# A change to a kernel

A Trainium2 kernel in raw Bass. Each change is traced through the code before it is run; then its result is given, and at the end why.

## The reference

~~~python
import numpy as np
import jax
import jax.numpy as jnp
def _softmax(x, axis=-1):
    return jax.nn.softmax(x, axis=axis)
def _gelu(x):
    return jax.nn.gelu(x, approximate=True)
def _silu(x):
    return jax.nn.silu(x)
def _sigmoid(x):
    return jax.nn.sigmoid(x)
def _layernorm(x, axis=-1, eps=1e-05):
    m = jnp.mean(x, axis=axis, keepdims=True)
    v = jnp.var(x, axis=axis, keepdims=True)
    return (x - m) / jnp.sqrt(v + eps)
def _scatter_add(tgt, idx, src, axis=0):
    return tgt.at[idx].add(src)
def _segment_sum(src, seg, n):
    return jax.ops.segment_sum(src, seg, n)
kernel_name = 'mk_adj_resnorm_d1_adj_r2_32e0d1'
def setup_inputs(seed: int=0):
    np.random.seed(seed)
    _w = jnp.asarray
    def _rec_inputs():
        import jax
        import jax.numpy as jnp
        _gk = jax.random.key(seed)
        x = -8.776e-05 + 1 * jax.random.normal(jax.random.fold_in(_gk, 1), (8192, 128), jnp.float32)
        _a = jax.random.bernoulli(jax.random.fold_in(_gk, 2), 0.000244141, (8192, 8192))
        _a = jnp.logical_or(_a, jnp.eye(8192, dtype=bool))
        _af = _a.astype(jnp.float32)
        _af = _af * jax.random.uniform(jax.random.fold_in(_gk, 3), (8192, 8192), jnp.float32, 0.05, 1)
        adj = _af
        return (x, adj)
    x, adj = _rec_inputs()
    def _L0_gnn_setup():
        import jax, jax.numpy as jnp
        import numpy as np
        N = 10000
        D = 128
        F = 128
        K = F // 8
        key = jax.random.key(seed)
        k1, k2, k3, k4, k5 = jax.random.split(key, 5)
        h = jax.random.normal(k1, (N, D), dtype=jnp.float32)
        adj = jax.random.uniform(k2, (N, N), dtype=jnp.float32)
        W1 = jax.random.normal(k3, (D, K), dtype=jnp.float32) * 0.05
        W2 = jax.random.normal(k4, (K, D, F), dtype=jnp.float32) * 0.05
        b = jax.random.normal(k5, (K, F), dtype=jnp.float32) * 0.05
        return {'h': h, 'adj': adj, 'W1': W1, 'W2': W2, 'b': b}
    _L0_gnn_all = _L0_gnn_setup()
    _L0_gnn_in = {k: v for k, v in _L0_gnn_all.items() if k in ('W1', 'W2', 'b')}
    del _L0_gnn_all
    return {'x': x, 'adj': adj, 'L0_gnn_W1': _L0_gnn_in['W1'], 'L0_gnn_W2': _L0_gnn_in['W2'], 'L0_gnn_b': _L0_gnn_in['b']}
def reference(x, adj, L0_gnn_W1, L0_gnn_W2, L0_gnn_b):
    import jax
    import jax.numpy as jnp
    def _L0_gnn_ref(h, adj, W1, W2, b):
        import jax, jax.numpy as jnp
        import numpy as np
        N = 10000
        D = 128
        F = 128
        K = F // 8
        node = h @ W1
        hw = jnp.einsum('nc,kcf->nkf', h, W2)
        x = jnp.einsum('nk,nkf->nf', node, hw)
        x = adj @ x
        x = x + node @ b
        return jax.nn.relu(x)
    x = _layernorm(x + _L0_gnn_ref(x, adj, L0_gnn_W1, L0_gnn_W2, L0_gnn_b), axis=-1)
    return x
_drawn_inputs = setup_inputs
def setup_inputs(seed=0):
    import zlib
    import numpy as np
    out = dict(_drawn_inputs(seed))
    spreads = {}
    factors = {}
    for name, (base, spread) in spreads.items():
        noise = np.random.default_rng([zlib.crc32(name.encode()), seed]).standard_normal(out[name].shape)
        drawn = base * np.exp(spread * noise) if base else spread * noise
        out[name] = jnp.asarray(drawn.astype(out[name].dtype))
    for name, factor in factors.items():
        out[name] = (out[name] * factor).astype(out[name].dtype)
    return out
~~~

## The kernel

This version passes the check below. Lines that stand in the diff are not repeated here, as marked.

~~~python
from contextlib import ExitStack
import concourse.bass as bass
from concourse import mybir
F32 = mybir.dt.float32
F32R = mybir.dt.float32r
BF16 = mybir.dt.bfloat16
ALU = mybir.AluOpType
ACT = mybir.ActivationFunctionType
P = 128
ROWS = 512
QT = ROWS // P
HT = 4
CHUNKS = (8, 16, 16, 24)
AR = 5
RING = 6
ACCS = 3
XR = 2
XH = 3
XS = 3
NR = 5
SQ = 32
SCRATCH = 1024
# ... lines 23 to 33 stand in the diff
    KA = K // 2
    KV = K - KA
    TILES = sum(CHUNKS)
    HALVES = TILES // HT
    PAIRS = TILES * NB // 2
    QUADS = PAIRS // 2
    LASTC = len(CHUNKS) - 1
    UNITS = len(CHUNKS) * NB
    LAST = UNITS - NB
    STEPS = 2 * TILES + 4
    END = NB - 1
    assert F == P and KB == 4 and KA == 8 and KV == 8 and TILES * P == NB * ROWS and 2 * K == SQ
    base = [sum(CHUNKS[:c]) for c in range(len(CHUNKS))]
    first = []
    where = []
    for c, size in enumerate(CHUNKS):
        for blk in range(NB):
            first.append(len(where))
            where += [(c, blk, base[c] + 2 * n) for n in range(size // 2)]
    first.append(PAIRS)
    chunk_end = [first[NB * (c + 1)] for c in range(len(CHUNKS))]
    def pos(j):
        if j < EARLY:
            return 2 * (j - LEAD)
        return 2 * (EARLY - LEAD) + 13 * (j - EARLY) // 4
    def taken(j):
        return pos(j) + min(BEHIND, 3 + max(0, pos(j) + 6) // 24)
    def burst_at(tile):
        return taken(2 * tile + 5)
    step_at = {pos(j): j for j in range(STEPS)}
    taken_at = {taken(j): j for j in range(STEPS)}
    burst_of = {burst_at(t): t for t in range(TILES)}
    START = pos(0)
    assert len(taken_at) == STEPS
    def drain_at(u):
        for x in range(first[u + 1] + 4, first[u + 1] + 8):
            if x in burst_of and u >= NB:
                return x
        return first[u + 1] + 5
    drain_of = {drain_at(u): u for u in range(UNITS)}
    assert len(step_at) == STEPS and len(burst_of) == TILES and len(drain_of) == UNITS
    def slot(tile):
        return (tile - base[2]) % TILES if tile >= base[2] else tile + CHUNKS[2]
    def x_step(tile):
        return max(2 * tile - 16, tile - HT)
    x_split_at = {x_step(t): t for t in range(2 * HT, TILES)}
    assert len(x_split_at) == TILES - 2 * HT
    def bias_unit(h):
# ... lines 82 to 88 stand in the diff
        def sem(name):
            return ctx.enter_context(nc.semaphore(name))
        def sb(name, shape, dtype=F32):
            return ctx.enter_context(nc.sbuf_tensor(name, shape, dtype))
        a_ring = sb("a_ring", [P, AR, HT, ROWS])
        hi_ring = sb("hi_ring", [P, RING, 2, ROWS], F32R)
        lo_ring = sb("lo_ring", [P, RING, 2, ROWS], F32R)
        acc_sb = sb("acc_sb", [P, NB, ROWS])
        with ExitStack() as early:
            w2_hi = early.enter_context(nc.sbuf_tensor("w2_hi", [P, K, F], F32R))
            w2_lo = early.enter_context(nc.sbuf_tensor("w2_lo", [P, K, F], F32R))
        x_blk = sb("x_blk", [P, XR, QT * F])
        fin = sb("fin", [P, 2, ROWS])
        y_sb = sb("y_sb", [P, 2, QT, F])
        o_sb = sb("o_sb", [P, 2, QT, F])
        mix_hi = sb("mix_hi", [P, CHUNKS[2] + CHUNKS[3], F], F32R)
        mix_lo = sb("mix_lo", [P, CHUNKS[2] + CHUNKS[3], F], F32R)
        mix_raw = sb("mix_raw", [P, 2, F])
        xT = sb("xT", [P, XS, ROWS])
        xT_hi = sb("xT_hi", [P, XH, ROWS], F32R)
        xT_lo = sb("xT_lo", [P, XH, ROWS], F32R)
        scaled = sb("scaled", [P, 2, KA, F])
        w2_home = NB - 1 - K * F // ROWS
        w2_sb = acc_sb[:, w2_home:NB - 1].rearrange("p n (k f) -> p (n k) f", f=F)
# ... lines 113 to 120 stand in the diff
        parts = sb("parts", [P, HT, 2, K])
        ident = sb("ident", [P, P])
        ones = mix_raw[:, 0]
        zeros = sb("zeros", [P, ROWS], BF16)
        eps_sb = sb("eps_sb", [P, 1])
        stats = sb("stats", [P, 2, QT, 6])
        mv = sb("mv", [P, 2, QT, 2])
        std = sb("std", [P, 2, QT])
        rstd = sb("rstd", [P, 2, QT])
        shift = sb("shift", [P, 2, QT])
# ... lines 131 to 140 stand in the diff
        ident_set = sem("ident_set")
        w1_hi_done = sem("w1_hi_done")
        w1_lo_done = sem("w1_lo_done")
        b_hi_done = sem("b_hi_done")
# ... lines 145 to 152 stand in the diff
        node_done = sem("node_done")
        nT_hi_done = sem("nT_hi_done")
        nT_lo_done = sem("nT_lo_done")
        node_turned = sem("node_turned")
        node_ready = sem("node_ready")
        prod_done = sem("prod_done")
        scaled_done = sem("scaled_done")
        folded = sem("folded")
        added = sem("added")
        summed = sem("summed")
# ... lines 163 to 169 stand in the diff
        copied = sem("copied")
        drained = sem("drained")
        b_used = sem("b_used")
        xb_in = [sem(f"xb_in{s}") for s in range(XR)]
        o_turned = sem("o_turned")
        y_done = sem("y_done")
        stats_done = sem("stats_done")
        mv_done = sem("mv_done")
        std_done = sem("std_done")
        rstd_done = sem("rstd_done")
        shift_done = sem("shift_done")
# ... lines 181 to 205 stand in the diff
                return step + 1 + max(0, step - 4)
            step = 2 * tile + q + 2
            return min(step + 1, 2 * TILES) + step - 3
        block = ctx.enter_context(nc.Block())
# ... lines 210 to 219 stand in the diff
                sp.dma_start(a_ring[:, i % AR], adj_d[i]).then_inc(a_in[i % AR], 16)
            def load_rows(e):
                if e >= XR:
                    sp.wait_ge(y_done, e - XR + 1)
# ... lines 224 to 233 stand in the diff
                load_adj(i)
            halves, rows = XS, 0
            for i in range(AR, QUADS):
                x = 2 * (i - AR) + 2
                while halves < HALVES and x >= burst_at(HT * halves - 18) + 3:
                    load_x(halves)
                    halves += 1
                if rows < NB and x >= first[LAST + rows - 1] + 10:
                    load_rows(rows)
                    rows += 1
                load_adj(i)
            assert halves == HALVES and rows == NB
            sp.wait_ge(normed_dve, QT // 2)
            sp.dma_start(out[NB - 1, :, ROWS // 2:], o_sb[:, END % 2, QT // 2:].rearrange("p q f -> p (q f)")
                         ).then_inc(out_stored[END % 2], 16)
            for s in range(2):
                sp.wait_ge(out_stored[s], 16 * (NB // 2 + (s == END % 2)))
        @block.gpsimd
        def _(pool):
            nc.gpsimd.memset(eps_sb[:], EPS)
            nc.gpsimd.memset(ones, 1.0).then_inc(ones_set, 1)
            pool.wait_ge(ones_set, 1)
            nc.gpsimd.affine_select(out=ident[:], in_=ones, compare_op=ALU.is_equal, fill=0.0, base=0,
# ... lines 257 to 270 stand in the diff
                if tile >= 2:
                    pool.wait_ge(added, KV * (tile - 2) + 2)
                nc.gpsimd.tensor_tensor(folded_sum[:, tile % 2], sc[:, 0:2], sc[:, 2:4], ALU.add).then_inc(folded, 1)
            def lo_of_mix(tile):
# ... lines 275 to 287 stand in the diff
                if 0 <= w + 1 < TILES:
                    fold(w + 1)
                if w + 9 < TILES:
                    lo_of_x(w + 9)
                if w >= 1:
                    lo_of_mix(w - 1)
        @block.scalar
        def _(act):
# ... lines 296 to 323 stand in the diff
                if tile >= base[3]:
                    act.wait_ge(used, chunk_end[0] if slot(tile) < slot(base[1]) else chunk_end[1])
                nc.scalar.copy(mix_hi[:, slot(tile)], mix_raw[:, tile % 2]).then_inc(mix_hi_done, 1)
# ... lines 327 to 334 stand in the diff
                if j - 2 in node_of:
                    hi_of_node(node_of[j - 2])
            def hi_part(x):
                i = x // 2
                if x % 2 == 0:
                    act.wait_ge(a_in[i % AR], 16 * (i // AR + 1))
                if x >= RING:
                    act.wait_ge(used, x - RING + 1)
# ... lines 343 to 350 stand in the diff
                nc.scalar.copy(acc_sb[:, u], acc[u % ACCS][:]).then_inc(copied, 1)
            def deviation(e):
                act.wait_ge(mv_done, QT * (e + 1))
                if e >= 2:
                    act.wait_ge(rstd_done, e - 1)
                nc.scalar.activation(std[:, e % 2], mv[:, e % 2, :, 1], ACT.Sqrt, bias=eps_sb[:]).then_inc(std_done, 1)
            def normalise(e):
                act.wait_ge(shift_done, e + 1)
                if e >= 2:
                    act.wait_ge(out_stored[e % 2], 16 * (e // 2))
                for q in range(QT // 2 if e == END else QT):
                    nc.scalar.activation(o_sb[:, e % 2, q], y_sb[:, e % 2, q], ACT.Identity,
                                         scale=rstd[:, e % 2, q:q + 1], bias=shift[:, e % 2, q:q + 1]
                                         ).then_inc(normed, 1)
            def store(e):
                if e == END:
                    act.wait_ge(normed, QT * e + QT // 2)
                    act.dma_start(out[e, :, 0:ROWS // 2], o_sb[:, e % 2, 0:QT // 2].rearrange("p q f -> p (q f)")
                                  ).then_inc(out_stored[e % 2], 16)
# ... lines 370 to 389 stand in the diff
                if x - 3 in burst_of:
                    hi_of_mix(burst_of[x - 3])
                if x in drain_of and drain_of[x] < NB:
                    copy_out(drain_of[x])
                if x - 11 in ends:
                    deviation(ends[x - 11])
                if x - 13 in ends:
                    normalise(ends[x - 13])
                if x - 15 in ends:
                    store(ends[x - 15])
        @block.vector
# ... lines 401 to 420 stand in the diff
                                        ).then_inc(node_turned, 1)
                if h >= 2:
                    dve.wait_ge(scaled_done, KA * HT * (h - 1))
                    dve.wait_ge(added, KV * HT * (h - 1))
                dve.wait_ge(node_turned, P // SQ * (h + 1))
                nc.vector.tensor_tensor(node[:, h % 2], parts[:, :, 0], parts[:, :, 1], ALU.add
# ... lines 427 to 433 stand in the diff
                if q == 2:
                    dve.wait_ge(folded, 2 * (tile + 1))
                    if tile >= 2:
                        dve.wait_ge(summed, tile - 1)
                dve.wait_ge(prod_done, bank_no(tile, q))
                for k in range(KB * q, KB * (q + 1)):
                    n = k - KA
                    if n >= 2:
                        dve.wait_ge(added, KV * tile + n - 1)
                    prior = folded_sum if n < 2 else part
                    nc.vector.scalar_tensor_tensor(
                        out=part[:, par, n % 2], in0=prod[q][:, F * (k % KB):F * (k % KB + 1)],
                        scalar=node[:, h % 2, tile % HT, k:k + 1], in1=prior[:, par, n % 2],
                        op0=ALU.mult, op1=ALU.add).then_inc(added, 1)
            def complete(tile):
                dve.wait_ge(added, KV * (tile + 1))
                if tile >= 2:
                    dve.wait_ge(mix_lo_done, tile - 1)
                else:
                    dve.wait_ge(ident_set, 1)
                nc.vector.tensor_tensor(mix_raw[:, tile % 2], part[:, tile % 2, 0], part[:, tile % 2, 1],
                                        ALU.add).then_inc(summed, 1)
            def drain(u):
                c, blk = divmod(u, NB)
                dve.wait_ge(used, first[u + 1])
                wait_drained(dve, u - NB)
                if c < LASTC:
                    nc.vector.tensor_tensor(acc_sb[:, blk], acc[u % ACCS][:], acc_sb[:, blk],
                                            ALU.add).then_inc(drained, 1)
                    return
                if blk >= 2:
                    dve.wait_ge(o_turned, blk - 1)
                halves = [slice(0, ROWS // 2), slice(ROWS // 2, ROWS)] if blk == END else [slice(0, ROWS)]
                for n in halves:
                    nc.vector.tensor_tensor(fin[:, blk % 2, n], acc[u % ACCS][:, n], acc_sb[:, blk, n], ALU.add
                                            ).then_inc(drained, 1)
            def residual(e):
                dve.wait_ge(o_turned, e + 1)
                dve.wait_ge(xb_in[e % XR], 16 * (e // XR + 1))
                if e >= 2:
                    dve.wait_ge(normed, QT * (e - 1))
                y = y_sb[:, e % 2].rearrange("p q f -> p (q f)")
                if e < END:
                    nc.vector.scalar_tensor_tensor(out=y, in0=turned[e % 2][:], scalar=0.0, in1=x_blk[:, e % XR],
                                                   op0=ALU.max, op1=ALU.add).then_inc(y_done, 1)
                    return
                for half in range(2):
                    n = slice(ROWS // 2 * half, ROWS // 2 * (half + 1))
                    dve.wait_ge(o_turned, e + 1 + half)
                    nc.vector.scalar_tensor_tensor(out=y[:, n], in0=turned[(e + half) % 2][:, n], scalar=0.0,
                                                   in1=x_blk[:, e % XR, n], op0=ALU.max, op1=ALU.add
                                                   ).then_inc(y_done, 1)
            def moments(e):
                dve.wait_ge(y_done, e + 1 + (e == END))
                if e >= 2:
                    dve.wait_ge(mv_done, QT * (e - 1))
                for q in range(QT):
                    nc.vector.bn_stats(stats[:, e % 2, q], y_sb[:, e % 2, q]).then_inc(stats_done, 1)
            def variances(e):
                dve.wait_ge(stats_done, QT * (e + 1))
                if e >= 2:
                    dve.wait_ge(std_done, e - 1)
                    dve.wait_ge(shift_done, e - 1)
                for q in range(QT):
                    nc.vector.bn_aggr(mv[:, e % 2, q], stats[:, e % 2, q]).then_inc(mv_done, 1)
            def scales(e):
                dve.wait_ge(std_done, e + 1)
                if e >= 2:
                    dve.wait_ge(normed, QT * (e - 1))
                nc.vector.reciprocal(rstd[:, e % 2], std[:, e % 2]).then_inc(rstd_done, 1)
                dve.wait_ge(rstd_done, e + 1)
                nc.vector.scalar_tensor_tensor(out=shift[:, e % 2], in0=mv[:, e % 2, :, 0], scalar=-1.0,
                                               in1=rstd[:, e % 2], op0=ALU.mult, op1=ALU.mult).then_inc(shift_done, 1)
            def normalise(e):
                dve.wait_ge(shift_done, e + 1)
                dve.wait_ge(out_stored[e % 2], 16 * (e // 2))
                for q in range(QT // 2, QT):
# ... lines 511 to 543 stand in the diff
                    combine(burst_of[x], 2)
                    combine(burst_of[x], 3)
                if x in drain_of and drain_of[x] >= NB:
                    drain(drain_of[x])
                if x - 9 in ends:
                    residual(ends[x - 9])
                    moments(ends[x - 9])
                    variances(ends[x - 9])
                if x - 11 in ends:
                    scales(ends[x - 11])
            normalise(END)
# ... lines 555 to 563 stand in the diff
                node_pass(h, xT_lo, True)
# ... lines 565 to 578 stand in the diff
                elif 0 < tile:
                    pe.wait_ge(added, KV * (tile - 1) + KB * (q - 1))
                n = slice(P * (tile % HT), P * (tile % HT + 1))
                hi, lo = xT_hi[:, h % XH, n], xT_lo[:, h % XH, n]
                w = slice(KB * q, KB * (q + 1))
                w_hi = w2_hi[:, w].rearrange("p k f -> p (k f)")
                w_lo = w2_lo[:, w].rearrange("p k f -> p (k f)")
                if tile == 0:
                    wait_w2_hi(pe, q)
                nc.tensor.matmul(prod[q][:], hi, w_hi, start=True, stop=False)
                if tile == 0 and q == 0:
                    wait_x_lo(pe, HT)
                    node_pass(0, xT_lo, False).then_inc(node_done, 1)
                nc.tensor.matmul(prod[q][:], lo, w_hi, start=False, stop=False)
# ... lines 593 to 599 stand in the diff
                    products(j // 2, j % 2)
            def step_d(j):
                if j >= 4:
                    products(j // 2 - 2, 2 + j % 2)
                if j in node_of:
                    make_node(node_of[j])
            def pair(x, u):
                c, blk, t = where[x]
                s = x % RING
                sums = acc[u % ACCS][:]
                if blk == 0:
# ... lines 611 to 617 stand in the diff
                    nc.tensor.matmul(sums, mix_hi[:, slot(t + n)], hi_ring[:, s, n], start=False, stop=False)
                pe.wait_ge(lo_done, x + 1)
                for n in range(2):
                    ins = nc.tensor.matmul(sums, mix_hi[:, slot(t + n)], lo_ring[:, s, n], start=False,
                                           stop=(x == first[u + 1] - 1 and n == 1))
                ins.then_inc(used, 1)
            def bias_term(u):
                h = bias_at[u]
                if u == bias_order[0]:
                    pe.wait_ge(b_hi_done, 1)
                    pe.wait_ge(b_lo_done, 2)
                pe.wait_ge(nT_hi_done, h + 1)
                pe.wait_ge(nT_lo_done, h + 1)
                nc.tensor.matmul(acc[u % ACCS][:], b_hl[:], nT[:, h % NR], start=False, stop=False).then_inc(b_used, 1)
            def turn(e):
                wait_drained(pe, LAST + e)
                if e >= 2:
                    pe.wait_ge(y_done, e - 1)
                else:
                    pe.wait_ge(scaled_done, KA * TILES)
                if e == END:
                    pe.wait_ge(y_done, e)
                    for q in range(QT):
                        if q == QT // 2:
                            wait_drained(pe, LAST + e + 1)
                        n = slice(P * q, P * (q + 1))
                        ins = nc.tensor.transpose(turned[(e + 2 * q // QT) % 2][:, n], fin[:, e % 2, n], ident[:])
                        if 2 * q % QT == QT - 2:
                            ins.then_inc(o_turned, 1)
                    return
                if e == 0:
                    pe.wait_ge(ident_set, 1)
                for q in range(QT):
                    ins = nc.tensor.transpose(turned[e % 2][:, P * q:P * (q + 1)], fin[:, e % 2, P * q:P * (q + 1)],
                                              ident[:])
                ins.then_inc(o_turned, 1)
            pe.wait_ge(zeros_set, 1)
# ... lines 655 to 661 stand in the diff
            for x in range(START, PAIRS + 3):
                if 0 <= x < PAIRS:
                    u += x == first[u + 1]
                    pair(x, u)
                if x in step_at:
                    step_a(step_at[x])
                if x - 1 in step_at:
                    step_d(step_at[x - 1])
                if x - 2 in ends:
                    turn(ends[x - 2])
                if x == first[u] + 2 and u in bias_at:
                    bias_term(u)
def kernel(x, adj, L0_gnn_W1, L0_gnn_W2, L0_gnn_b):
    import numpy as np
    import concourse.bacc as bacc
    from concourse.bass_utils import run_bass_kernel_spmd
    N, D = x.shape
    K, _, F = L0_gnn_W2.shape
    NB, QT = N // ROWS, ROWS // P
    nc = bacc.Bacc("TRN2", target_bir_lowering=False, num_devices=1, dynamic_dma_scratch_size=SCRATCH)
    tiles = adj.reshape(NB, ROWS, N // P, P)
# ... lines 683 to 692 stand in the diff
    arrays = {name: np.ascontiguousarray(a) for name, a in arrays.items()}
    ins = [nc.dram_tensor(name, a.shape, mybir.dt.from_np(a.dtype), kind="ExternalInput").ap()
           for name, a in arrays.items()]
    out = nc.dram_tensor("out", [NB, P, QT * F], F32, kind="ExternalOutput").ap()
    graph_norm_kernel(nc, *ins, out)
    got = run_bass_kernel_spmd(nc, [arrays], core_ids=[0]).results[0]["out"]
    return np.ascontiguousarray(got.reshape(NB, P, QT, F).transpose(0, 2, 1, 3).reshape(N, F))
~~~

## The check

Each version is built for the chip and then run in the instruction-level simulator with its race detector on. The run must end, and the outputs must be finite and agree with the reference within bounds. A version can fail by a data race, a semaphore race, a deadlock, NaN or inf, wrong values, a read of memory that it has not written, or a refusal by the build. The simulator fills memory that was never written with NaN and refuses most reads of bytes that still belong to an earlier tile.

## Change 1, to the kernel above

~~~diff
--- before.py
+++ after.py
@@ -23,11 +23,11 @@
 LEAD = 22
 EARLY = 54
 BEHIND = 7
-AHEAD = 1
-WARM = 8
+WARM = 7
+SB = 3
 EPS = 1e-05
-def graph_norm_kernel(nc, xT_d, xrow_d, adj_d, W1, W2, b, out):
-    NB = xT_d.shape[0]
+def graph_norm_kernel(nc, first_d, xT_d, xrow_d, adj_d, W2, b, out):
+    NB = xrow_d.shape[0]
     F = b.shape[1]
     K = 4 * W2.shape[2] // F
     KB = 512 // F
@@ -82,7 +82,7 @@
         return next(u for u in range(h, UNITS, NB) if first[u] >= pos(8 * h - 4) + 4)
     bias_at = {bias_unit(h): h for h in range(HALVES)}
     bias_order = sorted(bias_at)
-    node_of = {max(5, 8 * h - 5): h for h in range(1, HALVES)}
+    node_of = {8 * h - 5: h for h in range(1, HALVES)}
     def bias_count(h):
         return bias_order.index(bias_unit(h)) + 1
     with ExitStack() as ctx:
@@ -113,8 +113,12 @@
         folded_sum = sb("folded_sum", [P, 2, 2, F])
         part = sb("part", [P, 2, 2, F])
         node = sb("node", [P, 2, HT, K])
-        w1_sb = acc_sb[:, NB - 1, 0:P].rearrange("p (i s k) -> p i s k", s=2, k=K)
-        b_sb = acc_sb[:, NB - 1, P:P + F]
+        first_home = w2_home - 1
+        staged = acc_sb[:].rearrange("p n r -> p (n r)")
+        first_sb = staged[:, ROWS * first_home - P:ROWS * (first_home + 1)]
+        w1_sb = first_sb[:, 0:P].rearrange("p (i s k) -> p i s k", s=2, k=K)
+        x0_sb = first_sb[:, P:P + ROWS]
+        b_sb = acc_sb[:, NB - 1, 0:F]
         w1_hl = sb("w1_hl", [P, P // SQ, 2, K], F32R)
         b_hl = sb("b_hl", [P, F], F32R)
         nT = sb("nT", [P, NR, ROWS], F32R)
@@ -131,10 +135,10 @@
         bank = [ctx.enter_context(nc.psum_tensor(f"bank{i}", [P, 512], F32)) for i in range(8)]
         acc = [bank[0], bank[1], bank[6]]
         prod = bank[2:6]
-        node_ps = bank[7]
+        node_bank = [bank[7], bank[1]]
         turned = [bank[2], bank[3]]
         x_in = [sem(f"x_in{h}") for h in range(XS)]
-        w1_in = sem("w1_in")
+        first_in = sem("first_in")
         b_in = sem("b_in")
         w2_in = [sem(f"w2_in{q}") for q in range(4)]
         ones_set = sem("ones_set")
@@ -145,8 +149,10 @@
         b_lo_done = sem("b_lo_done")
         w2_hi_done = sem("w2_hi_done")
         w2_hi_dve = sem("w2_hi_dve")
+        w2_lo_pool = sem("w2_lo_pool")
         zeros_set = sem("zeros_set")
-        x0_lo_done = sem("x0_lo_done")
+        x_hi_dve = sem("x_hi_dve")
+        x_lo_dve = sem("x_lo_dve")
         w2_lo_done = sem("w2_lo_done")
         xT_hi_done = sem("xT_hi_done")
         xT_lo_done = sem("xT_lo_done")
@@ -163,7 +169,6 @@
         mix_hi_done = sem("mix_hi_done")
         mix_lo_done = sem("mix_lo_done")
         a_in = [sem(f"a_in{s}") for s in range(AR)]
-        hi_ahead = sem("hi_ahead")
         hi_done = sem("hi_done")
         lo_done = sem("lo_done")
         used = sem("used")
@@ -181,25 +186,37 @@
         normed = sem("normed")
         normed_dve = sem("normed_dve")
         out_stored = [sem(f"out_stored{s}") for s in range(2)]
-        def wait_hi(engine, x):
-            if x < AHEAD:
-                engine.wait_ge(hi_ahead, x + 1)
-            else:
-                engine.wait_ge(hi_done, x - AHEAD + 1)
+        def node_ps(h):
+            return node_bank[h == 1]
+        def scaled_of(tile):
+            if tile % SB < 2:
+                return scaled[:, tile % SB]
+            return fin[:].rearrange("p s (k f) -> p (s k) f", f=F)
         def wait_drained(engine, u):
             if u < NB:
                 engine.wait_ge(copied, u + 1)
             else:
                 engine.wait_ge(drained, u - NB + 1)
+        def wait_x_hi(engine, tiles):
+            if tiles <= 2 * HT:
+                engine.wait_ge(x_hi_dve, (tiles + HT - 1) // HT)
+            else:
+                engine.wait_ge(xT_hi_done, tiles - 2 * HT)
         def wait_x_lo(engine, tiles):
-            engine.wait_ge(x0_lo_done, 1)
-            if tiles > HT:
-                engine.wait_ge(xT_lo_done, tiles - HT)
+            if tiles <= 2 * HT:
+                engine.wait_ge(x_lo_dve, (tiles + HT - 1) // HT)
+            else:
+                engine.wait_ge(xT_lo_done, tiles - 2 * HT)
         def wait_w2_hi(engine, q):
             if q < 2:
                 engine.wait_ge(w2_hi_done, q + 1)
             else:
                 engine.wait_ge(w2_hi_dve, q - 1)
+        def wait_w2_lo(engine, q):
+            if q < 2:
+                engine.wait_ge(w2_lo_pool, q + 1)
+            else:
+                engine.wait_ge(w2_lo_done, q - 1)
         def bank_no(tile, q):
             if q < 2:
                 step = 2 * tile + q
@@ -210,10 +227,10 @@
         @block.sync
         def _(sp):
             def load_x(h):
-                if h >= XS:
-                    sp.wait_ge(xT_hi_done, HT * (h - XS + 1))
+                if h > XS:
+                    wait_x_hi(sp, HT * (h - XS + 1))
                     wait_x_lo(sp, HT * (h - XS + 1))
-                sp.dma_start(xT[:, h % XS], xT_d[h]).then_inc(x_in[h % XS], 16)
+                sp.dma_start(xT[:, h % XS], xT_d[h - 1]).then_inc(x_in[h % XS], 16)
             def load_adj(i):
                 if i >= AR:
                     sp.wait_ge(lo_done, 2 * (i - AR + 1))
@@ -224,10 +241,11 @@
                 else:
                     sp.wait_ge(prod_done, bank_no(TILES - 1, 3))
                 sp.dma_start(x_blk[:, e % XR], xrow_d[e]).then_inc(xb_in[e % XR], 16)
-            load_x(0)
+            sp.dma_start(first_sb, first_d).then_inc(first_in, 16)
             for q in range(4):
                 sp.dma_start(w2_sb[:, KB * q:KB * (q + 1)], W2[q].rearrange("c (k f) -> c k f", f=F)
                              ).then_inc(w2_in[q], 16)
+            sp.dma_start(b_sb, b).then_inc(b_in, 16)
             for h in range(1, XS):
                 load_x(h)
             for i in range(AR):
@@ -257,14 +275,11 @@
                                     pattern=[[-1, P]], channel_multiplier=1).then_inc(ident_set, 1)
             def lo_of_x(tile):
                 h, n = tile // HT, slice(P * (tile % HT), P * (tile % HT + 1))
-                pool.wait_ge(xT_hi_done, tile + 1)
+                wait_x_hi(pool, tile + 1)
                 nc.gpsimd.tensor_tensor(xT_lo[:, h % XH, n], xT[:, h % XS, n], xT_hi[:, h % XH, n],
                                         ALU.subtract).then_inc(xT_lo_done, 1)
-            def lo_of_half(h):
-                pool.wait_ge(xT_hi_done, HT * (h + 1))
-                nc.gpsimd.tensor_tensor(xT_lo[:, h], xT[:, h], xT_hi[:, h], ALU.subtract).then_inc(xT_lo_done, HT)
             def fold(tile):
-                sc = scaled[:, tile % 2]
+                sc = scaled_of(tile)
                 pool.wait_ge(scaled_done, KA * (tile + 1))
                 nc.gpsimd.tensor_tensor(sc[:, 0:4], sc[:, 0:4], sc[:, 4:8], ALU.add).then_inc(folded, 1)
                 pool.wait_ge(folded, 2 * tile + 1)
@@ -275,13 +290,17 @@
                 pool.wait_ge(mix_hi_done, tile + 1)
                 nc.gpsimd.tensor_tensor(mix_lo[:, slot(tile)], mix_raw[:, tile % 2], mix_hi[:, slot(tile)],
                                         ALU.subtract).then_inc(mix_lo_done, 1)
-            pool.wait_ge(ident_set, 1)
+            for q in range(2):
+                w = slice(KB * q, KB * (q + 1))
+                wait_w2_hi(pool, q)
+                nc.gpsimd.tensor_tensor(w2_lo[:, w], w2_sb[:, w], w2_hi[:, w], ALU.subtract).then_inc(w2_lo_pool, 1)
+            pool.wait_ge(b_in, 16)
+            nc.gpsimd.tensor_copy(b_hl[:], b_sb).then_inc(b_hi_done, 1)
             pool.wait_ge(b_hi_done, 1)
             for n, i in enumerate((1, 3)):
                 rows = slice(SQ * i, SQ * (i + 1))
                 nc.gpsimd.tensor_tensor(b_hl[rows], b_sb[rows], b_hl[rows], ALU.subtract).then_inc(b_lo_done, 1)
                 pool.wait_ge(b_lo_done, n + 1)
-            lo_of_half(1)
             for w in range(-1, TILES + 1):
                 if w < TILES and 0 <= burst_at(w) < PAIRS:
                     pool.wait_ge(lo_done, burst_at(w) + 1)
@@ -296,28 +315,25 @@
             def hi_of_x(tile):
                 h, n = tile // HT, slice(P * (tile % HT), P * (tile % HT + 1))
                 if tile % HT == 0:
-                    act.wait_ge(x_in[h % XS], 16 * (h // XS + 1))
+                    act.wait_ge(x_in[h % XS], 16 * (h // XS + (h % XS > 0)))
                 if h >= XH:
                     act.wait_ge(prod_done, bank_no(tile - XH * HT, 3))
                 nc.scalar.copy(xT_hi[:, h % XH, n], xT[:, h % XS, n]).then_inc(xT_hi_done, 1)
-            def hi_of_half(h):
-                act.wait_ge(x_in[h], 16)
-                nc.scalar.copy(xT_hi[:, h], xT[:, h]).then_inc(xT_hi_done, HT)
             def hi_of_node(h):
                 act.wait_ge(node_done, h + 1)
                 act.wait_ge(node_turned, P // SQ * (h + 1))
                 if h >= NR:
                     act.wait_ge(b_used, bias_count(h - NR))
-                nc.scalar.copy(nT[:, h % NR], node_ps[:]).then_inc(nT_hi_done, 1)
+                nc.scalar.copy(nT[:, h % NR], node_ps(h)[:]).then_inc(nT_hi_done, 1)
             def scale_bank(tile, q):
                 h = tile // HT
                 if tile % HT == 0 and q == 0:
                     act.wait_ge(node_ready, h + 1)
-                if q == 0 and tile >= 2:
-                    act.wait_ge(folded, 2 * (tile - 1))
+                if q == 0 and tile >= SB:
+                    act.wait_ge(folded, 2 * (tile - SB + 1))
                 act.wait_ge(prod_done, bank_no(tile, q))
                 for k in range(KB * q, KB * (q + 1)):
-                    nc.scalar.activation(scaled[:, tile % 2, k], prod[q][:, F * (k % KB):F * (k % KB + 1)],
+                    nc.scalar.activation(scaled_of(tile)[:, k], prod[q][:, F * (k % KB):F * (k % KB + 1)],
                                          ACT.Copy, scale=node[:, h % 2, tile % HT, k:k + 1]).then_inc(scaled_done, 1)
             def hi_of_mix(tile):
                 act.wait_ge(summed, tile + 1)
@@ -327,8 +343,7 @@
             def mix_step(j):
                 if j < 2 * TILES:
                     scale_bank(j // 2, j % 2)
-                if j == 1:
-                    hi_of_half(1)
+                if j == 3:
                     hi_of_node(0)
                 if j in x_split_at:
                     hi_of_x(x_split_at[j])
@@ -343,8 +358,10 @@
                 nc.scalar.copy(hi_ring[:, x % RING], a_ring[:, i % AR, 2 * (x % 2):2 * (x % 2) + 2]
                                ).then_inc(hi_done, 1)
             def copy_out(u):
-                if u >= w2_home:
-                    act.wait_ge(w2_lo_done, 4)
+                if u >= first_home - 1:
+                    wait_w2_lo(act, 1)
+                    wait_w2_lo(act, 3)
+                    wait_x_lo(act, HT)
                     act.wait_ge(w1_lo_done, 1)
                     act.wait_ge(b_lo_done, 2)
                 act.wait_ge(used, first[u + 1])
@@ -370,20 +387,15 @@
                     return
                 act.wait_ge(normed, QT * (e + 1))
                 act.dma_start(out[e], o_sb[:, e % 2].rearrange("p q f -> p (q f)")).then_inc(out_stored[e % 2], 16)
-            act.dma_start(w1_sb, W1.rearrange("c (i s k) -> c i s k", s=2, k=K)).then_inc(w1_in, 16)
-            act.dma_start(b_sb, b).then_inc(b_in, 16)
-            act.wait_ge(w1_in, 16)
+            act.wait_ge(first_in, 16)
             nc.scalar.copy(w1_hl[:], w1_sb).then_inc(w1_hi_done, 1)
-            hi_of_half(0)
             for q in range(2):
                 act.wait_ge(w2_in[q], 16)
                 w = slice(KB * q, KB * (q + 1))
                 nc.scalar.copy(w2_hi[:, w], w2_sb[:, w]).then_inc(w2_hi_done, 1)
-            act.wait_ge(b_in, 16)
-            nc.scalar.copy(b_hl[:], b_sb).then_inc(b_hi_done, 1)
             ends = {first[LAST + e + 1]: e for e in range(NB)}
             for x in range(START, PAIRS + 16):
-                if AHEAD <= x < PAIRS:
+                if 0 <= x < PAIRS:
                     hi_part(x)
                 if x in taken_at:
                     mix_step(taken_at[x])
@@ -401,20 +413,16 @@
         def _(dve):
             def lo_part(x):
                 i = x // 2
-                wait_hi(dve, x)
+                dve.wait_ge(hi_done, x + 1)
                 if x >= RING:
                     dve.wait_ge(used, x - RING + 1)
                 nc.vector.tensor_tensor(lo_ring[:, x % RING], a_ring[:, i % AR, 2 * (x % 2):2 * (x % 2) + 2],
                                         hi_ring[:, x % RING], ALU.subtract).then_inc(lo_done, 1)
-            def hi_part(x):
-                i = x // 2
-                dve.wait_ge(a_in[i], 16)
-                nc.vector.tensor_copy(hi_ring[:, x], a_ring[:, i, 2 * (x % 2):2 * (x % 2) + 2]).then_inc(hi_ahead, 1)
             def node_scales(h):
                 dve.wait_ge(node_done, h + 1)
                 if h >= 1:
                     dve.wait_ge(node_ready, h)
-                turned_node = node_ps[:].rearrange("p (t i n) -> p i t n", t=HT, i=P // SQ)
+                turned_node = node_ps(h)[:].rearrange("p (t i n) -> p i t n", t=HT, i=P // SQ)
                 for i in range(P // SQ):
                     rows = slice(SQ * i, SQ * (i + 1))
                     nc.vector.transpose(parts[rows].rearrange("p t s k -> p t (s k)"), turned_node[rows, i]
@@ -427,7 +435,7 @@
                                         ).then_inc(node_ready, 1)
             def lo_of_node(h):
                 dve.wait_ge(nT_hi_done, h + 1)
-                nc.vector.tensor_tensor(nT[P // 2:, h % NR], node_ps[P // 2:], nT[P // 2:, h % NR], ALU.subtract
+                nc.vector.tensor_tensor(nT[P // 2:, h % NR], node_ps(h)[P // 2:], nT[P // 2:, h % NR], ALU.subtract
                                         ).then_inc(nT_lo_done, 1)
             def combine(tile, q):
                 h, par = tile // HT, tile % 2
@@ -511,33 +519,35 @@
                     nc.vector.tensor_scalar(o_sb[:, e % 2, q], y_sb[:, e % 2, q], rstd[:, e % 2, q:q + 1],
                                             shift[:, e % 2, q:q + 1], ALU.mult, ALU.add).then_inc(normed_dve, 1)
             nc.vector.memset(zeros[:], 0.0).then_inc(zeros_set, 1)
+            dve.wait_ge(first_in, 16)
+            nc.vector.tensor_copy(xT_hi[:, 0], x0_sb).then_inc(x_hi_dve, 1)
             dve.wait_ge(w1_hi_done, 1)
             nc.vector.tensor_tensor(w1_hl[:, :, 1], w1_sb[:, :, 1], w1_hl[:, :, 1], ALU.subtract
                                     ).then_inc(w1_lo_done, 1)
-            dve.wait_ge(xT_hi_done, HT)
-            nc.vector.tensor_tensor(xT_lo[:, 0], xT[:, 0], xT_hi[:, 0], ALU.subtract).then_inc(x0_lo_done, 1)
-            for q in range(4):
+            dve.wait_ge(x_hi_dve, 1)
+            nc.vector.tensor_tensor(xT_lo[:, 0], x0_sb, xT_hi[:, 0], ALU.subtract).then_inc(x_lo_dve, 1)
+            node_scales(0)
+            for q in range(2, 4):
                 w = slice(KB * q, KB * (q + 1))
-                if q >= 2:
-                    dve.wait_ge(w2_in[q], 16)
-                    nc.vector.tensor_copy(w2_hi[:, w], w2_sb[:, w]).then_inc(w2_hi_dve, 1)
+                dve.wait_ge(w2_in[q], 16)
+                nc.vector.tensor_copy(w2_hi[:, w], w2_sb[:, w]).then_inc(w2_hi_dve, 1)
                 wait_w2_hi(dve, q)
                 nc.vector.tensor_tensor(w2_lo[:, w], w2_sb[:, w], w2_hi[:, w], ALU.subtract).then_inc(w2_lo_done, 1)
-                if q == 0:
-                    node_scales(0)
-            lo_of_node(0)
+            dve.wait_ge(x_in[1], 16)
+            nc.vector.tensor_copy(xT_hi[:, 1], xT[:, 1]).then_inc(x_hi_dve, 1)
+            dve.wait_ge(x_hi_dve, 2)
+            nc.vector.tensor_tensor(xT_lo[:, 1], xT[:, 1], xT_hi[:, 1], ALU.subtract).then_inc(x_lo_dve, 1)
             ends = {first[LAST + e + 1]: e for e in range(NB)}
-            for x in range(AHEAD):
-                hi_part(x)
-                lo_part(x)
-            scales_of = {taken(j + 1) + 1: h for j, h in node_of.items()}
+            scales_of = {taken(j + 1) + (h > 1): h for j, h in node_of.items()}
+            node_lo_of = {x + 2 + (h == 1): h for x, h in scales_of.items()}
+            node_lo_of[taken(4) + 3] = 0
             for x in range(START, PAIRS + 16):
-                if AHEAD <= x < PAIRS:
+                if 0 <= x < PAIRS:
                     lo_part(x)
                 if x in scales_of:
                     node_scales(scales_of[x])
-                if x - 2 in scales_of:
-                    lo_of_node(scales_of[x - 2])
+                if x in node_lo_of:
+                    lo_of_node(node_lo_of[x])
                 if x - 1 in burst_of:
                     complete(burst_of[x - 1])
                 if x in burst_of:
@@ -555,9 +565,9 @@
         @block.tensor
         def _(pe):
             def make_node(h):
-                pe.wait_ge(xT_hi_done, HT * (h + 1))
+                wait_x_hi(pe, HT * (h + 1))
                 wait_x_lo(pe, HT * (h + 1))
-                if h >= 1:
+                if h >= 2:
                     pe.wait_ge(nT_hi_done, h)
                     pe.wait_ge(nT_lo_done, h)
                     pe.wait_ge(node_turned, P // SQ * h)
@@ -565,14 +575,14 @@
                 node_pass(h, xT_hi, False).then_inc(node_done, 1)
             def node_pass(h, xp, start):
                 w1 = w1_hl[:].rearrange("p i s k -> p (i s k)")
-                return nc.tensor.matmul(node_ps[:], w1, xp[:, h % XH], start=start, stop=not start)
+                return nc.tensor.matmul(node_ps(h)[:], w1, xp[:, h % XH], start=start, stop=not start)
             def warm(count):
                 for _ in range(count):
                     nc.tensor.matmul(acc[0][:], zeros[:, 0:P], zeros[:], start=True, stop=True)
             def products(tile, q):
                 h = tile // HT
                 if q % 2 == 0 and tile > 0:
-                    pe.wait_ge(xT_hi_done, tile + 1)
+                    wait_x_hi(pe, tile + 1)
                     wait_x_lo(pe, tile + 1)
                 if 0 < tile and q < 2:
                     pe.wait_ge(scaled_done, KA * (tile - 1) + KB * (q + 1))
@@ -593,7 +603,7 @@
                 if tile == 0:
                     if q < 2:
                         warm(2 + q)
-                    pe.wait_ge(w2_lo_done, q + 1)
+                    wait_w2_lo(pe, q)
                 nc.tensor.matmul(prod[q][:], hi, w_lo, start=False, stop=True).then_inc(prod_done, 1)
             def step_a(j):
                 if j < 2 * TILES:
@@ -611,7 +621,10 @@
                     pe.wait_ge(mix_lo_done, t + 2)
                 if x == first[u] and u >= ACCS:
                     wait_drained(pe, u - ACCS)
-                wait_hi(pe, x)
+                if x == first[u] and u == 1:
+                    pe.wait_ge(nT_hi_done, 2)
+                    pe.wait_ge(nT_lo_done, 2)
+                pe.wait_ge(hi_done, x + 1)
                 for n in range(2):
                     nc.tensor.matmul(sums, mix_lo[:, slot(t + n)], hi_ring[:, s, n],
                                      start=(x == first[u] and n == 0), stop=False)
@@ -655,7 +668,7 @@
             warm(WARM)
             pe.wait_ge(w1_hi_done, 1)
             pe.wait_ge(w1_lo_done, 1)
-            pe.wait_ge(xT_hi_done, HT)
+            wait_x_hi(pe, HT)
             node_pass(0, xT_hi, True)
             ends = {first[LAST + e + 1]: e for e in range(NB)}
             u = 0
@@ -683,10 +696,10 @@
     quads = [tiles[:, :, sum(CHUNKS[:c]):sum(CHUNKS[:c + 1])].reshape(NB, ROWS, size // HT, HT, P)
              .transpose(0, 2, 4, 3, 1).reshape(-1, P, HT, ROWS) for c, size in enumerate(CHUNKS)]
     arrays = {
-        "x_cols": x.reshape(NB, ROWS, D).transpose(0, 2, 1),
+        "first": np.concatenate([np.tile(L0_gnn_W1, (1, P // K)), x[:ROWS].T], axis=1),
+        "x_cols": x[ROWS:].reshape(NB - 1, ROWS, D).transpose(0, 2, 1),
         "x_rows": x.reshape(NB, QT, P, D).transpose(0, 2, 1, 3).reshape(NB, P, QT * D),
         "adj": np.concatenate(quads),
-        "W1": np.tile(L0_gnn_W1, (1, P // K)),
         "W2": L0_gnn_W2.reshape(4, K // 4, D, F).transpose(0, 2, 1, 3).reshape(4, D, K * F // 4),
         "b": np.tile(L0_gnn_b, (P // K, 1)),
     }
~~~

### Trace

1. The diff, hunk by hunk.
- Constants: AHEAD goes, WARM is 7, SB is 3. The signature gains `first_d` and loses `xT_d[0]` and W1.
- `node_of` becomes `{8*h-5: h}`.
- `first_sb` is staged in `acc_sb`; `b_sb` moves to column 0 of block 15.
- Node PSUM: `node_bank = [bank[7], bank[1]]`, with half 1 on `bank[1]`.
- Semaphores: `first_in`, `w2_lo_pool`, `x_hi_dve` and `x_lo_dve` are added; `w1_in`, `hi_ahead` and `x0_lo_done` go.
- `scaled_of` gives three slots, the third being `fin`.
- SP loads `first_d`, W2 and b, and `load_x(h)` reads `xT_d[h-1]`.
- Pool takes the first two w2_lo quarters and the b copy.
- ACT moves `hi_of_node(0)` to j == 3 and reworks the `copy_out` waits.
- DVE takes x halves 0 and 1, and schedules `lo_of_node` through `node_lo_of`.
- PE changes its waits, and unit 1 gains waits on nT.
- Host: the arrays `first` and `x_cols` are reshaped.

2. Staging. NB = 16, so w2_home = 15 - 4 = 11 and first_home = 10. `first_sb` covers columns 4992 to 5631, the last 128 of block 9 and all of block 10. W2 is in blocks 11 to 14 and b in block 15, so nothing overlaps. Does `copy_out` overwrite these early? `if u >= first_home - 1` starts at u = 9 and waits for w2_lo_pool 2, w2_lo_done 2, x_lo_dve 1, w1_lo_done and b_lo_done 2. These cover the last readers. The host array is [128, 128 + 512], matching.

3. x loads. Halves 1 and 2 use slots 1 and 2; half 3 uses slot 0 for the first time, so `if h > XS` rightly skips its wait. The ACT wait for h = 3 is 16*(1 + 0) = 16, for h = 4 it is 32, and for h = 2 it is 16. These counts agree with the loads. `wait_x_hi` for 9 tiles asks xT_hi_done 1, and ACT splits start at tile 8, so that count agrees too.

4. The third scaled slot. `scaled_of(2)` returns `fin[:].rearrange(...)`, [P, 8, 128], 4 KiB per partition. Where does `fin` lie? w2_hi and w2_lo are 8 KiB each and sit in `with ExitStack() as early`, which closes before `x_blk` (4 KiB), `fin` (4), `y_sb` (4) and `o_sb` (4) are allocated. These four make exactly the 16 KiB released.

5. Could `fin` lie elsewhere? Printed tensors in KiB per partition: a_ring 40, hi_ring 24, lo_ring 24, acc_sb 32, the early 16, mix_hi 20, mix_lo 20, mix_raw 1, xT 6, xT_hi 6, xT_lo 6, scaled 8, folded_sum 2, part 2, nT 10, zeros 1, and five of 0.5 (node, w1_hl, b_hl, parts, ident). The sum is 220.5 KiB, or 225,792 bytes, plus under 1 KiB of small ones. The Trainium skill's SBUF page gives 224 KiB active, and SCRATCH takes 1 more. Another 4 KiB for `fin` does not fit, so it shares the released bytes. In order, x_blk covers w2_hi k 0..7 and `fin` covers w2_hi k 8..15. `load_rows` confirms the sharing: the first x_blk loads wait for `prod_done, bank_no(TILES - 1, 3)`, the last use of w2.

6. Are w2_hi k 8..15 still live when tile 2 is scaled? `products` reads `w2_hi[:, KB*q:KB*(q+1)]` for every tile. PE order: step_a(4) runs products(2,0), and step_d(4), one x later, runs products(0,2), which reads k 8..11. bank_no(2,0) = 5; bank_no(0,2) uses step 4 and gives min(5,128) + 1 = 6.

7. ACT at mix_step(4) runs scale_bank(2,0). Its folded wait needs `tile >= SB`, false for tile 2. It waits `prod_done` 5, then writes scaled_of(2) k 0..3, the bytes of w2_hi k 8..11. Product 6 reads those bytes with nothing between. Does PE wait for ACT here? products(0,2) has tile 0, so `elif 0 < tile` skips; the waits left are w2_hi_dve and w2_lo_done, both DVE. Does ACT wait for product 6? Its count stops at 5. The pair is unordered, and scale_bank(2,1) against products(0,3) is another such pair. After that, every q = 2, 3 product would use overwritten weights.

8. DVE schedule. node_of[3] = 1, so scales_of[taken(4) + 0] = 1, and `node_lo_of` has key taken(4) + 2 + 1 for h = 1. The next line, `node_lo_of[taken(4) + 3] = 0`, has the same key: pos(4) = -36, taken = -33, key -30 for both. The entry for h = 1 is replaced, so lo_of_node(1) never runs.

9. Consequence: make_node(2), in step_d(11), waits `nT_lo_done` 2. Only lo_of_node(0) has incremented it. The next, lo_of_node(2), waits nT_hi_done 3, which needs node_done 3 from make_node(2). That is a cycle, and PE stops there.

10. Which comes first? The clash in step 7 arises at j = 4, well ahead of j = 11. Reaching j = 4 needs node_ready 1 (DVE node_scales(0), before the loop) and scaled_done 12; make_node(1) needs x_hi_dve 2 and x_lo_dve 2, also done before the loop. Nothing blocks PE or ACT before tile 2.

11. Remaining places. `bank[1]` for node 1: unit 1's pair waits nT_hi_done 2 and nT_lo_done 2, and warm uses acc[0] only. Pool's b copy waits b_in, and b_lo waits b_hi_done. Pool touches no PSUM in the new lines. The new operands are on engines that may access them.

12. Weighing. Two faults stand: `fin` as scaled scratch over live w2_hi, and the lost lo_of_node(1). The first is met at tile 2 and is unordered by any wait; the second would hang later, at half 2. The forecast is a data race between ACT's write of `scaled_of(2)` and PE's read of w2_hi, with the deadlock as the runner-up should the detector miss the pair.

Verdict before the run: it fails with a data race (chance of passing: 2 in 100).

### Result

The version read memory that it had not written, or went out of bounds.

~~~text
RuntimeError: Attempt to read data for sbuf tensor w2_hi (id: 10) accessed memory that's potentially conflicting with
  - fin (line 92, 
~~~

## Trying a fix

Step 7 found it: the refused `w2_hi` read is a product after ACT wrote tile 2 through `fin`; the message is cut after "line 92". Steps 8 and 9 also hold. A repair needs scratch outside live w2, within step 5's space, and a separate key for half 0.

~~~diff
--- before.py
+++ after.py
@@ -108,5 +108,8 @@
         xT_hi = sb("xT_hi", [P, XH, ROWS], F32R)
         xT_lo = sb("xT_lo", [P, XH, ROWS], F32R)
-        scaled = sb("scaled", [P, 2, KA, F])
+        with ExitStack() as brief:
+            zeros = brief.enter_context(nc.sbuf_tensor("zeros", [P, ROWS], BF16))
+        scaled_up = sb("scaled_up", [P, 2, KB, F])
+        scaled = sb("scaled", [P, SB, KB, F])
         w2_home = NB - 1 - K * F // ROWS
         w2_sb = acc_sb[:, w2_home:NB - 1].rearrange("p n (k f) -> p (n k) f", f=F)
@@ -126,5 +129,4 @@
         ident = sb("ident", [P, P])
         ones = mix_raw[:, 0]
-        zeros = sb("zeros", [P, ROWS], BF16)
         eps_sb = sb("eps_sb", [P, 1])
         stats = sb("stats", [P, 2, QT, 6])
@@ -189,8 +191,8 @@
         def node_ps(h):
             return node_bank[h == 1]
-        def scaled_of(tile):
-            if tile % SB < 2:
+        def scaled_of(tile, q):
+            if q == 0:
                 return scaled[:, tile % SB]
-            return fin[:].rearrange("p s (k f) -> p (s k) f", f=F)
+            return scaled_up[:, tile % 2]
         def wait_drained(engine, u):
             if u < NB:
@@ -280,7 +282,7 @@
                                         ALU.subtract).then_inc(xT_lo_done, 1)
             def fold(tile):
-                sc = scaled_of(tile)
+                sc, up = scaled_of(tile, 0), scaled_of(tile, 1)
                 pool.wait_ge(scaled_done, KA * (tile + 1))
-                nc.gpsimd.tensor_tensor(sc[:, 0:4], sc[:, 0:4], sc[:, 4:8], ALU.add).then_inc(folded, 1)
+                nc.gpsimd.tensor_tensor(sc, sc, up, ALU.add).then_inc(folded, 1)
                 pool.wait_ge(folded, 2 * tile + 1)
                 if tile >= 2:
@@ -332,7 +334,9 @@
                 if q == 0 and tile >= SB:
                     act.wait_ge(folded, 2 * (tile - SB + 1))
+                if q == 1 and tile >= 2:
+                    act.wait_ge(folded, 2 * (tile - 2) + 1)
                 act.wait_ge(prod_done, bank_no(tile, q))
                 for k in range(KB * q, KB * (q + 1)):
-                    nc.scalar.activation(scaled_of(tile)[:, k], prod[q][:, F * (k % KB):F * (k % KB + 1)],
+                    nc.scalar.activation(scaled_of(tile, q)[:, k % KB], prod[q][:, F * (k % KB):F * (k % KB + 1)],
                                          ACT.Copy, scale=node[:, h % 2, tile % HT, k:k + 1]).then_inc(scaled_done, 1)
             def hi_of_mix(tile):
@@ -541,5 +545,5 @@
             scales_of = {taken(j + 1) + (h > 1): h for j, h in node_of.items()}
             node_lo_of = {x + 2 + (h == 1): h for x, h in scales_of.items()}
-            node_lo_of[taken(4) + 3] = 0
+            node_lo_of[taken(4) + 2] = 0
             for x in range(START, PAIRS + 16):
                 if 0 <= x < PAIRS:
~~~

The k 0..3 halves keep three slots; the k 4..7 halves keep two, guarded by the first fold of tile - 2. Scratch grows by 2 KiB, while `zeros` gives back 1 KiB: its last warm read precedes product 2, which ACT awaits before writing `scaled_up`. Keys -31 and -30 run both node remainders in order. Main risks are the tight SBUF total, the new overlay and a further hidden fault; passing is likelier than not. Chance of passing: 77 in 100.

The patched version passed the check.

The run confirms that the two mends together pass, SBUF space and the `zeros` overlay included; the patched version was not run on a chip. The patch cures the overlap: no scaled product goes to `fin`. It gives up the third slot for k 4..7, so the second bank of a tile waits for the first fold of tile - 2. The new key `taken(4) + 2` was tested only together with the rest, so that hunk is not proven alone.

## Why change 1 failed

The deciding rule is the check's own, as the message shows it: a read of `w2_hi` bytes that `fin` has taken over is refused. It needs no race here, since one such read is ordered after the write. In `step_a(6)`, products(3,0) waits `scaled_done` 8*2 + 4*1 = 20, and the last 4 of these are tile 2's first bank. PE then runs products(1,2) in `step_d(6)`, which reads k 8..11. Which read tripped is not printed.

Before the change, `scaled` had two slots of its own. `fin` was first written by a drain of the last chunk, whose pairs need every tile's mix and so every product.

The second fault follows a rule of Python: a second assignment to a dictionary key replaces the first. The lost call takes its `nT_lo_done` increment with it, and `make_node(2)` waits for that.

By the code, a chip would be harmed by the overlap too (not run): the matmuls would use scaled products as weights.

The trace in hindsight. Steps 4 to 7 reach the right bytes; the false step is 12, "The forecast is a data race between ACT's write of `scaled_of(2)` and PE's read of w2_hi". It ranked the unordered pair with product 6 above a read that is ordered and still wrong, and assumed that the race detector speaks first. Step 7 ends with "every q = 2, 3 product would use overwritten weights" and does not follow it. The check's statement on bytes of another tile, set beside such a read, gives the result that came.

The counts in steps 5, 6 and 8 hold on recounting. The shared key of step 8 is real in the code but comes later, at make_node(2); its hang was not run.

To carry over. When scratch is moved into a tensor that reuses bytes of a closed allocation, find the last read of the old tensor and compare it with the first write of the new one. If a wait places an old read of the shared bytes after that write, the old tensor has not written them again in between, and the read is one that the check refuses (it refuses most), the refusal does not depend on timing, unless another fault ends the run first. An old read that nothing orders against the write can be refused too, where it happens to come later.
